# A change to a kernel

A Trainium2 kernel in Tile. Each change is traced through the code before it is run; then its result is given, and at the end why.

## The inputs

From the reference program:

~~~python
kernel_name = 'mk_flamingo_gated_d1_seqx_r4_b3d528'
~~~

The reference program's inputs, by name, type and shape:

~~~text
x: float32 [4, 512, 256]
ctx_1024: float32 [4, 512, 256]
g_xattn: float32 [1]
g_ffn: float32 [1]
L0_xattn_W_kv: float32 [256, 512]
L0_xattn_W_q: float32 [256, 256]
L0_xattn_W_proj: float32 [256, 256]
L0_xattn_b_proj: float32 [256]
L0_ffn_gate_w: float32 [8, 256]
L0_ffn_w_up: float32 [8, 768, 256]
L0_ffn_w_down: float32 [8, 256, 384]
L0_ffn_sg_gate: float32 [384, 256]
L0_ffn_sg_up: float32 [384, 256]
L0_ffn_sg_down: float32 [256, 384]
~~~

## The kernel

This version passes the check below.

~~~python
from contextlib import ExitStack
from itertools import islice
import concourse.bass as bass
import concourse.tile as tile
from concourse import mybir
from concourse.masks import make_identity
from concourse._compat import with_exitstack
F32 = mybir.dt.float32
FR = mybir.dt.float32r
BF = mybir.dt.bfloat16
I32 = mybir.dt.int32
U32 = mybir.dt.uint32
AF = mybir.ActivationFunctionType
ALU = mybir.AluOpType
AX = mybir.AxisListType
ENG = mybir.EngineType
PSUM = bass.MemoryType.PSUM
DRAM = bass.MemoryType.DRAM
P = 128
B, S, D = 4, 512, 256
H, HD = 16, 16
NT = S // P
GH = 4
NG = H // GH
E, F = 8, 384
N = B * S
RG = N + P
ROWS = E * RG + P
NSLOT = (2 * N) // P + E - 1
HT = S // 2
NB = {"mx": 3, "st": 2, "av": 1, "ms": 2}
LEAD = 24
STG = 5
RC = (0,)
RH = (0,)
TAIL = [2, 0, 2, 2, 2, 2, 1, 0, 0, 0, 0, 0, 1, 1, 1, 1, 1, 1, 0, 1, 1]
TURN = 3
LNB = 4
WARM = 60
D_POW, D_XN, D_LO, D_RK, D_MT, D_AVS, D_FIN, D_SIDE, D_LT, RATE = 2, 1, 3, 4, 2, 3, 5, 6, 2, 1.4
FEW = (2 * N) // P + E // 2
@with_exitstack
def kernel_body(
    ctx: ExitStack,
    tc: tile.TileContext,
    x: bass.AP,
    memT: bass.AP,
    g_x: bass.AP,
    g_f: bass.AP,
    wkv: bass.AP,
    wq: bass.AP,
    wp: bass.AP,
    bp: bass.AP,
    gateT: bass.AP,
    upT: bass.AP,
    dnT: bass.AP,
    sguT: bass.AP,
    sdT: bass.AP,
    out: bass.AP,
):
    nc = tc.nc
    class InOrder:
        def __init__(self, eng):
            self.eng = eng
        def __getattr__(self, name):
            f = getattr(self.eng, name)
            def call(*a, **k):
                i = f(*a, **k)
                tc.keep_in_program_order(i)
                return i
            return call
    tensor, scalar, vector = InOrder(nc.tensor), nc.scalar, nc.vector
    acts, vecs, gps = InOrder(nc.scalar), InOrder(nc.vector), InOrder(nc.gpsimd)
    const = ctx.enter_context(tc.tile_pool(name="const", bufs=1))
    dram = ctx.enter_context(tc.tile_pool(name="dram", bufs=1, space=DRAM))
    psum = ctx.enter_context(tc.tile_pool(name="psum", bufs=2, space=PSUM))
    def bank(tag, name):
        return psum.tile([P, 512], F32, tag=tag, name=name, bufs=NB[tag])
    def split(hi, lo, src, spare=None):
        if spare is not None:
            scalar.copy(spare, src)
        scalar.copy(hi, src)
        if spare is not None:
            nc.gpsimd.tensor_tensor(lo, spare, hi.bitcast(F32), ALU.subtract)
        else:
            vector.tensor_tensor(lo, src, hi.bitcast(F32), ALU.subtract)
    def part(hi, lo, src, eng, act=None):
        (act or scalar).copy(hi, src)
        eng.tensor_tensor(lo, src, hi.bitcast(F32), ALU.subtract)
    def mm3(ps, lh, ll, rh, rl, n, pause=0):
        k = 0
        for c in range(n):
            for a, r in ((lh, rh), (lh, rl), (ll, rh)):
                tensor.matmul(ps, a(c), r(c), start=(k == 0), stop=(k == 3 * n - 1))
                k += 1
                if pause and k % pause == 0 and k < 3 * n:
                    yield True
    def run(*gens):
        for g in gens:
            for _ in g:
                pass
    def chain(*gens):
        for g in gens:
            yield from g
    def idle(n):
        for _ in range(n):
            yield
    shx = ctx.enter_context(ExitStack())
    shp = shx.enter_context(tc.tile_pool(name="shp", bufs=1, side="right"))
    late = ExitStack()
    lp1 = late.enter_context(tc.tile_pool(name="lp1", bufs=1, side="right"))
    att = ExitStack()
    aw = att.enter_context(tc.tile_pool(name="aw", bufs=1))
    ap2 = att.enter_context(tc.tile_pool(name="ap2", bufs=2))
    ident = const.tile([P, P], F32, name="ident")
    make_identity(nc, ident)
    mhalf = const.tile([P, 1], F32, name="mhalf")
    nc.gpsimd.memset(mhalf, -0.5)
    WU = 2 * 2 * F
    WD = 3 * D
    sh = shp.tile([P, WU + WD], FR, name="sh")
    sl = shp.tile([P, WU + WD], FR, name="sl")
    wh = aw.tile([P, 2, 3 * D], FR, name="wh")
    wl = aw.tile([P, 2, 3 * D], FR, name="wl")
    ph = lp1.tile([P, 2, D], FR, name="ph")
    pl = lp1.tile([P, 2, D], FR, name="pl")
    gh = lp1.tile([P, 2, E], FR, name="gh")
    gl = lp1.tile([P, 2, E], FR, name="gl")
    tg = const.tile([P, 2], F32, name="tg")
    tgx = tg[:, 0:1]
    tgf = tg[:, 1:2]
    tgb = lp1.tile([P, D], F32, name="tgb")
    meta = const.tile([1, 2 * NSLOT + 1], I32, name="meta")
    rows_d = dram.tile([ROWS, 2], F32, name="rows_d")
    xn_d = dram.tile([RG, D], F32, name="xn_d")
    xt_d = [dram.tile([P, 2, 2, S], F32, name=f"xt_d{b}") for b in range(B)]
    x1_d = [dram.tile([P, NT, D], F32, name=f"x1_d{b}") for b in range(B)]
    state, early = {}, {}
    xin, cin, xtt, attns, dds = {}, {}, {}, {}, {}
    scatters = []
    wait = mybir.DependencyInfo(mybir.DependencyClass.Sync, mybir.DependencyReason.DATA)
    def load_x(b):
        xt = lp1.tile([P, NT, D], F32, tag="xt", name=f"xt_{b}", bufs=3)
        for i in range(2):
            InOrder(nc.sync).dma_start(
                out=xt[:, 2 * i : 2 * i + 2, :], in_=x[b, i * HT : (i + 1) * HT].rearrange("(t p) d -> p t d", p=P)
            )
        xin[b] = xt
    def load_c(b):
        ch = aw.tile([P, 2, S], FR, tag="ch", name=f"ch_{b}")
        cl = aw.tile([P, 2, S], FR, tag="cl", name=f"cl_{b}")
        ct = aw.tile([P, 2, S], F32, tag="ct", name=f"ct_{b}")
        InOrder(nc.sync).dma_start(out=ct, in_=memT[b].rearrange("(c p) n -> p c n", p=P))
        cin[b] = ch, cl, ct
    def load_w(src, nm, eng=None):
        w = src.shape[1]
        st = ap2.tile([P, 2, D], F32, tag="spare", name=f"w_{nm}", bufs=3)
        InOrder(eng or nc.sync).dma_start(out=st[:, :, :w], in_=src.rearrange("(c p) f -> p c f", p=P))
        return st[:, :, :w]
    def moments(xs, nm):
        st = lp1.tile([P, NT, 6], F32, tag="ln_st", name=f"lnst_{nm}", bufs=2)
        mv = lp1.tile([P, NT, 2], F32, tag="ln_mv", name=f"lnmv_{nm}", bufs=LNB)
        for t in range(NT):
            vecs.bn_stats(st[:, t, :], xs(t))
            if t:
                vecs.bn_aggr(mv[:, t - 1, :], st[:, t - 1, :])
            yield
        vecs.bn_aggr(mv[:, NT - 1, :], st[:, NT - 1, :])
        y = lp1.tile([P, NT], F32, tag="ln_y", name=f"lny_{nm}", bufs=LNB)
        gps.tensor_scalar(y, mv[:, :, 1], 1e-5, None, ALU.add)
        gps.tensor_tensor(y, y, mhalf.to_broadcast([P, NT]), ALU.pow)
        h = lp1.tile([P, NT], F32, tag="ln_h", name=f"lnh_{nm}", bufs=LNB)
        gps.tensor_tensor(h, mv[:, :, 0], y, ALU.mult)
        gps.tensor_scalar(h, h, -1.0, None, ALU.mult)
        early[nm] = h, y
    def layernorm(xs, outs, nm, vec, pool):
        st = lp1.tile([P, NT, 6], F32, tag="ln_st", name=f"lnst_{nm}", bufs=2)
        mv = lp1.tile([P, NT, 2], F32, tag="ln_mv", name=f"lnmv_{nm}", bufs=LNB)
        for t in range(NT):
            vec.bn_stats(st[:, t, :], xs(t))
            vec.bn_aggr(mv[:, t, :], st[:, t, :])
        y = lp1.tile([P, NT], F32, tag="ln_y", name=f"lny_{nm}", bufs=LNB)
        pool.tensor_scalar(y, mv[:, :, 1], 1e-5, None, ALU.add)
        pool.tensor_tensor(y, y, mhalf.to_broadcast([P, NT]), ALU.pow)
        yield
        for t in range(NT):
            vec.tensor_scalar(outs(t), xs(t), mv[:, t, 0:1], y[:, t : t + 1], ALU.subtract, ALU.mult)
    def spare(nm, on):
        return ap2.tile([P, S], F32, tag="spare", name=f"spare_{nm}", bufs=3) if on else None
    def halves_of(hi, lo, src, nm, relief):
        if relief:
            sp = spare(nm, True)
            acts.copy(sp, src)
            acts.copy(hi, src)
            nc.gpsimd.tensor_tensor(lo, sp, hi.bitcast(F32), ALU.subtract)
            yield
        else:
            acts.copy(hi, src)
            yield True
            vecs.tensor_tensor(lo, src, hi.bitcast(F32), ALU.subtract)
    def transposed(src, hi, lo, nm, paced=True):
        for c in range(2):
            ps = bank("ms", f"tp_{nm}_{c}")
            for t in range(NT):
                tensor.transpose(ps[:, t * P : (t + 1) * P], src(t, c), ident)
            if paced:
                yield from halves_of(hi[:, c, :], lo[:, c, :], ps, f"{nm}_{c}", c in RC)
            else:
                split(hi[:, c, :], lo[:, c, :], ps)
                yield
    vext, qst, kst = [], [], []
    for i in range(2):
        vext.append(aw.tile([P, NT, H, 32], F32, name=f"vext{i}"))
    for i in range(3):
        qst.append(aw.tile([P, 2, 2, S], FR, name=f"qst{i}"))
        kst.append(aw.tile([P, 2, S], FR, name=f"kst{i}"))
    def fill_stacks(i, eng):
        eng.memset(qst[i].bitcast(F32), 0.0)
        eng.memset(kst[i].bitcast(F32), 1.0)
    def fill_vext(i):
        gps.memset(vext[i][:, :, :, HD:32], 0.0)
        gps.memset(vext[i][:, :, :, HD : HD + 1], 1.0)
    def prep_c(b):
        ch, cl, ct = cin[b]
        for c in range(2):
            part(ch[:, c], cl[:, c], ct[:, c], nc.gpsimd, acts)
            yield
    def shift(b):
        gps.tensor_tensor(xin[b], xin[b], tgb.unsqueeze(1).to_broadcast([P, NT, D]), ALU.add)
    def norm(xs, outs, nm):
        if nm not in early:
            yield from moments(xs, nm)
            yield D_POW
        h, y = early[nm]
        for t in range(NT):
            acts.activation(outs(t), xs(t), AF.Identity, bias=h[:, t : t + 1], scale=y[:, t : t + 1])
            yield
        yield D_XN
    def prep_x(b):
        xt = xin[b]
        xn = aw.tile([P, NT, D], F32, tag="xn", name=f"xn_{b}")
        yield from norm(lambda t: xt[:, t, :], lambda t: xn[:, t, :], f"a{b}")
        nc.gpsimd.tensor_tensor(xt, xt, tgb.unsqueeze(1).to_broadcast([P, NT, D]), ALU.add)
        th = aw.tile([P, 2, S], FR, tag="th", name=f"th_{b}")
        tl = aw.tile([P, 2, S], FR, tag="tl", name=f"tl_{b}")
        xtt[b] = th, tl
        yield from transposed(lambda t, c: xn[:, t, c * P : (c + 1) * P], th, tl, f"x{b}")
        yield D_LO
    def values(b):
        ch, cl, _ = cin[b]
        for t in range(NT):
            ps = bank("ms", f"v_{b}_{t}")
            yield from mm3(
                ps[:, 0:D],
                lambda c: ch[:, c, t * P : (t + 1) * P],
                lambda c: cl[:, c, t * P : (t + 1) * P],
                lambda c: wh[:, c, 2 * D : 3 * D],
                lambda c: wl[:, c, 2 * D : 3 * D],
                2,
                3,
            )
            acts.copy(vext[b % 2][:, t, :, 0:HD], ps[:, 0:D].rearrange("p (h d) -> p h d", d=HD))
            yield
    def heads(n, sides=(1, 0), pinned=None, queue=None):
        b, j = n // 2, n % 2
        for side in sides:
            hi, lo = cin[b][:2] if side else xtt[b]
            ps = bank("ms" if n else "st", f"p_{n}_{side}")
            c0 = side * D + j * P
            yield from mm3(
                ps,
                lambda c: wh[:, c, c0 : c0 + P],
                lambda c: wl[:, c, c0 : c0 + P],
                lambda c: hi[:, c, :],
                lambda c: lo[:, c, :],
                2,
                2,
            )
            hl = ap2.tile([P, 2, S], FR, tag="hl", name=f"hl_{n}_{side}")
            if pinned:
                part(hl[:, 0, :], hl[:, 1, :], ps, *pinned)
            else:
                yield from halves_of(hl[:, 0, :], hl[:, 1, :], ps, f"h{n}_{side}", n > 1 and side in RH)
            dd = dram.tile([8, 48, S], F32, name=f"dd_{n}_{side}")
            dds[n, side] = dd
            for k, o in ((0, 0), (1, 0), (2, 1)) if side == 0 else ((0, 0), (2, 0), (1, 1)):
                (queue or nc.sync).dma_start(out=dd[:, k * HD : (k + 1) * HD], in_=hl[:, o, :].bitcast(F32))
            yield
    def stack(gg, sides=(1, 0), queue=None):
        n, o = gg // 2, GH * (gg % 2)
        q = qst[gg % 3].bitcast(F32)
        k = kst[gg % 3].bitcast(F32)
        for side in sides:
            src = dds[n, side][o : o + GH].rearrange("(i t) r n -> t r i n", t=2)
            for t in range(2):
                r = slice(64 * t, 64 * t + 48)
                (queue or nc.sync).dma_start(out=k[r] if side else q[r, :, t, :], in_=src[t])
    def maxima(groups):
        def finish(gg, mx):
            mps = bank("ms", f"mt_{gg}")
            tensor.transpose(mps[0 : GH * NT, 0:P], mx.rearrange("p h t -> p (h t)"), ident)
            mt = ap2.tile([GH * NT, P], FR, tag="mt", name=f"mtn_{gg}")
            acts.activation(mt, mps[0 : GH * NT, 0:P], AF.Copy, scale=-1.0)
            nc.sync.dma_start(out=qst[gg % 3].bitcast(F32)[P - 1 : P], in_=mt.bitcast(F32))
        prev = None
        for gg in groups:
            q, k = qst[gg % 3], kst[gg % 3]
            mx = ap2.tile([P, GH, NT], F32, tag="mx", name=f"mx_{gg}")
            for i in range(GH):
                for t in range(NT):
                    if prev is not None and (i, t) == (0, D_MT):
                        finish(*prev)
                        prev = None
                    ps = bank("mx", f"s_{gg}_{i}_{t}")
                    tensor.matmul(
                        ps,
                        q[0 : P - 1, i // 2, i % 2, t * P : (t + 1) * P],
                        k[0 : P - 1, i // 2, :],
                        start=True,
                        stop=True,
                    )
                    vecs.tensor_reduce(mx[:, i, t : t + 1], ps, AX.X, ALU.max)
                    yield
            prev = (gg, mx)
        for _ in range(D_MT):
            yield
        finish(*prev)
    def exact(gg):
        b, g = gg // NG, gg % NG
        q, k = qst[gg % 3], kst[gg % 3]
        if g == 0:
            attns[b] = lp1.tile([P, NT, D], F32, tag="attn", name=f"attn_{b}")
        av = None
        def avs(kt, et):
            for i in range(GH):
                tensor.matmul(
                    av[32 * i : 32 * i + 32, :],
                    vext[b % 2][:, kt, GH * g + i, :],
                    et[:, i, :],
                    start=(kt == 0),
                    stop=(kt == NT - 1),
                )
        prev = None
        for kt in range(NT):
            et = ap2.tile([P, GH, S], F32, tag="et", name=f"et_{gg}_{kt}")
            for i in range(GH):
                u = NT * kt + i
                if gg > 0 and u == D_AVS:
                    state["avs"]()
                if gg > 0 and u == D_FIN:
                    state["fin"]()
                more = gg == B * NG - 1 or (gg == B * NG - 2 and kt >= 2)
                ps = bank("mx" if more and i % 2 else "st", f"st_{gg}_{kt}_{i}")
                tensor.matmul(
                    ps, k[:, i // 2, kt * P : (kt + 1) * P], q[:, i // 2, i % 2, :], start=True, stop=True
                )
                acts.activation(et[:, i, :], ps, AF.Exp, scale=0.25)
                if i == 1:
                    if kt > 0:
                        if kt == 1:
                            av = bank("av", f"av_{gg}")
                        avs(kt - 1, prev)
                    elif gg > 0:
                        state["av"]()
                yield
            prev = et
        def last_av():
            avs(NT - 1, prev)
        def copy_av():
            av_s = ap2.tile([P, S], F32, tag="avs", name=f"avs_{gg}")
            acts.copy(av_s, av)
            state["av_s"] = av_s
        def fin():
            attn = attns[b]
            av_s = state["av_s"]
            ps = bank("ms", f"avt_{gg}")
            for t in range(NT):
                tensor.transpose(ps[:, t * P : (t + 1) * P], av_s[:, t * P : (t + 1) * P], ident)
            pv = ps.rearrange("p (n d) -> p n d", d=32)
            rc = ap2.tile([P, NT * GH], F32, tag="rc", name=f"rc_{gg}")
            vecs.reciprocal(rc, pv[:, :, HD])
            vecs.tensor_tensor(
                attn[:, :, g * 64 : (g + 1) * 64].rearrange("p t (h d) -> p t h d", d=HD),
                pv[:, :, 0:HD].rearrange("p (t h) d -> p t h d", t=NT),
                rc.rearrange("p (t h) -> p t h", t=NT).unsqueeze(3).to_broadcast([P, NT, GH, HD]),
                ALU.mult,
            )
        state["av"] = last_av
        state["avs"] = copy_av
        state["fin"] = fin
    def post(b):
        relief = b < B - 1
        acts_, vecs_ = (acts, vecs) if relief else (scalar, vector)
        attn = attns[b]
        x1 = xin[b]
        ah = lp1.tile([P, 2, S], FR, tag="ah", name=f"ah_{b}")
        al = lp1.tile([P, 2, S], FR, tag="al", name=f"al_{b}")
        yield from transposed(lambda t, c: attn[:, t, c * P : (c + 1) * P], ah, al, f"o{b}", relief)
        yield D_LO
        for t in range(NT):
            ps = bank("ms", f"o_{b}_{t}")
            yield from mm3(
                ps[:, 0:D],
                lambda c: ah[:, c, t * P : (t + 1) * P],
                lambda c: al[:, c, t * P : (t + 1) * P],
                lambda c: ph[:, c, :],
                lambda c: pl[:, c, :],
                2,
                3,
            )
            vecs_.scalar_tensor_tensor(x1[:, t, :], ps[:, 0:D], tgx, x1[:, t, :], ALU.mult, ALU.add)
            yield
        nc.sync.dma_start(out=x1_d[b], in_=x1)
        rt = lp1.tile([P, NT, D], F32, tag="rt", name=f"rt_{b}")
        if relief:
            yield from norm(lambda t: x1[:, t, :], lambda t: rt[:, t, :], f"f{b}")
        else:
            run(layernorm(lambda t: x1[:, t, :], lambda t: rt[:, t, :], f"f{b}", vector, nc.gpsimd))
        nc.sync.dma_start(out=xn_d[b * S : (b + 1) * S, :].rearrange("(t p) d -> p t d", p=P), in_=rt)
        ent = lp1.tile([P, NT, 2, 2], F32, tag="ent", name=f"ent_{b}")
        nc.gpsimd.iota(ent.bitcast(I32)[:, :, :, 0], pattern=[[P, NT], [0, 2]], base=b * S, channel_multiplier=1)
        if not relief:
            yield
        xh = lp1.tile([P, 2, 2, S], FR, tag="xh", name=f"xh_{b}")
        yield from transposed(lambda t, c: rt[:, t, c * P : (c + 1) * P], xh[:, 0], xh[:, 1], f"f{b}", relief)
        nc.sync.dma_start(out=xt_d[b], in_=xh.bitcast(F32))
        yield D_LO
        ps = bank("ms", f"lg_{b}")
        yield from mm3(
            ps[0:E, :],
            lambda c: gh[:, c, :],
            lambda c: gl[:, c, :],
            lambda c: xh[:, 0, c, :],
            lambda c: xh[:, 1, c, :],
            2,
            2,
        )
        ls = lp1.tile([E, S], F32, tag="ls", name=f"ls_{b}")
        acts_.copy(ls, ps[0:E, :])
        yield D_LT
        lt = bank("ms", f"lt_{b}")
        for t in range(NT):
            tensor.transpose(lt[:, t * E : (t + 1) * E], ls[:, t * P : (t + 1) * P], ident[0:E, 0:E])
        lg = lp1.tile([P, NT, E], F32, tag="lg", name=f"lgs_{b}")
        vecs_.tensor_copy(lg.rearrange("p t e -> p (t e)"), lt[:, 0 : NT * E])
        v8 = lp1.tile([P, NT, 8], F32, tag="v8", name=f"v8_{b}")
        i8 = lp1.tile([P, NT, 8], U32, tag="i8", name=f"i8_{b}")
        for t in range(NT):
            vecs_.max(v8[:, t, :], lg[:, t, :])
            vecs_.max_index(i8[:, t, :], v8[:, t, :], lg[:, t, :])
            if t == 1:
                yield
        yield
        ix = lp1.tile([P, NT, 2], F32, tag="ix", name=f"ix_{b}")
        vecs_.tensor_copy(ix, i8[:, :, 0:2])
        oh = lp1.tile([P, NT, 2, E], F32, tag="oh", name=f"oh_{b}")
        for c in range(2):
            vecs_.tensor_tensor(
                oh[:, :, c, :],
                iota8.unsqueeze(1).to_broadcast([P, NT, E]),
                ix[:, :, c].unsqueeze(2).to_broadcast([P, NT, E]),
                ALU.is_equal,
            )
        yield
        mb = lp1.tile([P, NT, E], BF, tag="mb", name=f"mb_{b}")
        vecs_.tensor_tensor(mb, oh[:, :, 0, :], oh[:, :, 1, :], ALU.add)
        for t in range(NT):
            i = b * NT + t
            vecs_.tensor_tensor(macc[:, i + 1, :], macc[:, i, :], mb[:, t, :], ALU.add)
        sm = lp1.tile([P, 3, NT], F32, tag="sm", name=f"sm_{b}")
        vecs_.tensor_tensor(sm[:, 0, :], v8[:, :, 1], v8[:, :, 0], ALU.subtract)
        acts_.activation(sm[:, 1, :], sm[:, 0, :], AF.Exp)
        yield D_RK
        rp = bank("ms", f"rk_{b}")
        tensor.matmul(rp[:, 0 : NT * E], tri, mb.rearrange("p t e -> p (t e)"), start=True, stop=False)
        tensor.matmul(
            rp[:, 0 : NT * E],
            ones_bf,
            macc[:, b * NT : (b + 1) * NT, :].rearrange("p t e -> p (t e)"),
            start=False,
            stop=True,
        )
        vecs_.tensor_scalar(sm[:, 2, :], sm[:, 1, :], 1.0, None, ALU.add)
        vecs_.reciprocal(sm[:, 0, :], sm[:, 2, :])
        vecs_.tensor_scalar(ent[:, :, 0, 1], sm[:, 0, :], tgf, None, ALU.mult)
        vecs_.tensor_tensor(ent[:, :, 1, 1], ent[:, :, 0, 1], sm[:, 1, :], ALU.mult)
        rk = lp1.tile([P, NT, E], F32, tag="rk", name=f"rks_{b}")
        vecs_.tensor_tensor(
            rk,
            rp[:, 0 : NT * E].rearrange("p (t e) -> p t e", e=E),
            ebase.unsqueeze(1).to_broadcast([P, NT, E]),
            ALU.add,
        )
        vecs_.tensor_tensor(oh, oh, rk.unsqueeze(2).to_broadcast([P, NT, 2, E]), ALU.mult)
        df = lp1.tile([P, NT, 2], F32, tag="df", name=f"df_{b}")
        vecs_.tensor_reduce(df, oh, AX.X, ALU.add)
        di = lp1.tile([P, NT, 2], I32, tag="di", name=f"di_{b}")
        vecs_.tensor_copy(di, df)
        for t in range(NT):
            for c in range(2):
                i = nc.gpsimd.indirect_dma_start(
                    out=rows_d,
                    out_offset=bass.IndirectOffsetOnAxis(ap=di[:, t, c : c + 1].bitcast(U32), axis=0),
                    in_=ent[:, t, c, :],
                    in_offset=None,
                    bounds_check=ROWS - 1,
                    oob_is_err=True,
                )
                tc.add_manual_dep(i.ins, state["pad"].ins.name, wait, reason="rows are filled once the pads lie there")
                tc.declare_no_dep(i.ins, group="rows", reason="no two scatters write the same row")
                tc.add_to_no_dep_group("rows", i.ins)
                scatters.append(i)
    def slot_table():
        cp = bank("ms", "cnt")
        tensor.matmul(cp[:, 0:E], ones_bf, macc[:, B * NT, :], start=True, stop=True)
        ci = lp1.tile([1, E], I32, name="ci")
        vector.tensor_scalar(ci, cp[0:1, 0:E], float(P - 1), None, ALU.add)
        cj = lp1.tile([1, E], I32, name="cj")
        vector.tensor_scalar(cj, ci, 7, None, ALU.logical_shift_right)
        nt = lp1.tile([1, E], F32, name="nt")
        vector.tensor_copy(nt, cj)
        cum = lp1.tile([1, E], F32, name="cum")
        vector.tensor_copy(cum, nt)
        for e in range(1, E):
            vector.tensor_tensor(cum[:, e : e + 1], cum[:, e - 1 : e], nt[:, e : e + 1], ALU.add)
        done = lp1.tile([1, NSLOT, E], F32, name="done")
        vector.tensor_tensor(done, cum.unsqueeze(1).to_broadcast([1, NSLOT, E]), slots, ALU.is_le)
        es = lp1.tile([1, NSLOT], F32, name="es")
        vector.tensor_reduce(es, done, AX.X, ALU.add)
        vector.tensor_tensor(done, done, nt.unsqueeze(1).to_broadcast([1, NSLOT, E]), ALU.mult)
        sb = lp1.tile([1, NSLOT], F32, name="sb")
        vector.tensor_reduce(sb, done, AX.X, ALU.add)
        vector.tensor_tensor(sb, slots[:, :, 0], sb, ALU.subtract)
        vector.tensor_scalar(sb, sb, float(P), None, ALU.mult)
        vector.scalar_tensor_tensor(sb, es, float(RG), sb, ALU.mult, ALU.add)
        vector.tensor_scalar(meta[:, 0:NSLOT], sb, float(E * RG), None, ALU.min)
        vector.tensor_copy(meta[:, 2 * NSLOT : 2 * NSLOT + 1], cum[:, E - 1 : E])
        vector.tensor_scalar(meta[:, NSLOT : 2 * NSLOT], es, float(E - 1), None, ALU.min)
        yield
    wk, wv, wq_ = slice(D, 2 * D), slice(2 * D, 3 * D), slice(0, D)
    ones_bf = const.tile([P, P], BF, name="ones_bf")
    vecs.memset(ones_bf, 1.0)
    ps = bank("ms", "warm")
    for _ in range(WARM):
        tensor.matmul(ps[:, 0:P], ones_bf, ones_bf, start=True, stop=True)
    load_x(0)
    stk = load_w(wkv[:, 0:D], "k")
    load_c(0)
    stq = load_w(wq, "q")
    load_x(1)
    stv = load_w(wkv[:, D : 2 * D], "v")
    load_x(2)
    sync = InOrder(nc.sync)
    sync.dma_start(out=tg[:, 0:1], in_=g_x.rearrange("(o c) -> o c", o=1).to_broadcast([P, 1]))
    sync.dma_start(out=tg[:, 1:2], in_=g_f.rearrange("(o c) -> o c", o=1).to_broadcast([P, 1]))
    sync.dma_start(out=tgb, in_=bp.rearrange("(o c) -> o c", o=1).to_broadcast([P, D]))
    fill_stacks(0, gps)
    xt = xin[0]
    xn = aw.tile([P, NT, D], F32, tag="xn", name="xn_0")
    ln = layernorm(lambda t: xt[:, t, :], lambda t: xn[:, t, :], "a0", vecs, gps)
    next(ln)
    part(wh[:, :, wk], wl[:, :, wk], stk, vecs, acts)
    run(ln)
    ch, cl, ct = cin[0]
    for c in range(2):
        part(ch[:, c], cl[:, c], ct[:, c], gps, acts)
    part(wh[:, :, wq_], wl[:, :, wq_], stq, vecs, acts)
    th = aw.tile([P, 2, S], FR, tag="th", name="th_0")
    tl = aw.tile([P, 2, S], FR, tag="tl", name="tl_0")
    xtt[0] = th, tl
    for c in range(2):
        ps = bank("ms", f"tp_x0_{c}")
        for t in range(NT):
            tensor.transpose(ps[:, t * P : (t + 1) * P], xn[:, t, c * P : (c + 1) * P], ident)
        part(th[:, c], tl[:, c], ps, vecs, acts)
    run(heads(0, (1,), (vecs, acts), sync), heads(0, (0,), (vecs, acts), sync))
    stack(0, (1, 0), sync)
    fill_stacks(1, gps)
    acts.activation(tg, tg, AF.Tanh)
    part(wh[:, :, wv], wl[:, :, wv], stv, vecs, acts)
    vecs.tensor_scalar(tgb, tgb, tgx, None, ALU.mult)
    run(moments(lambda t: xin[1][:, t, :], "a1"))
    fill_vext(0)
    stack(1, (1, 0), sync)
    fill_stacks(2, gps)
    shift(0)
    fill_vext(1)
    run(moments(lambda t: xin[2][:, t, :], "a2"))
    tri = const.tile([P, P], BF, name="tri")
    gps.affine_select(
        tri, ones_bf, pattern=[[1, P]], compare_op=ALU.is_gt, fill=0.0, base=0, channel_multiplier=-1
    )
    iota8 = lp1.tile([P, E], F32, name="iota8")
    gps.iota(iota8, pattern=[[1, E]], base=0, channel_multiplier=0, allow_small_or_imprecise_dtypes=True)
    ebase = lp1.tile([P, E], F32, name="ebase")
    gps.iota(ebase, pattern=[[RG, E]], base=0, channel_multiplier=0, allow_small_or_imprecise_dtypes=True)
    slots = lp1.tile([1, NSLOT, E], F32, name="slots")
    gps.iota(
        slots, pattern=[[1, NSLOT], [0, E]], base=0, channel_multiplier=0, allow_small_or_imprecise_dtypes=True
    )
    macc = lp1.tile([P, B * NT + 1, E], BF, name="macc")
    gps.memset(macc[:, 0, :], 0.0)
    def rest_of_start():
        stp, stg = load_w(wp, "p"), load_w(gateT, "g")
        yield 3
        part(ph, pl, stp, nc.gpsimd, acts)
        yield
        part(gh, gl, stg, nc.gpsimd, acts)
        yield
        nblk = ROWS // P
        zero = ap2.tile([P, D], F32, tag="avs", name="zero")
        nc.gpsimd.memset(zero, 0.0)
        nc.gpsimd.dma_start(out=out[N : N + P, :], in_=zero)
        nc.gpsimd.dma_start(out=xn_d[N : N + P, :], in_=zero)
        pad = ap2.tile([P, nblk, 2], I32, tag="avs", name="pad")
        nc.gpsimd.memset(pad, 0)
        nc.gpsimd.iota(pad[:, :, 0], pattern=[[1, nblk]], base=0, channel_multiplier=nblk)
        yield 2
        vecs.tensor_scalar(pad[:, :, 0], pad[:, :, 0], P - 1, None, ALU.bitwise_and)
        vecs.tensor_scalar(pad[:, :, 0], pad[:, :, 0], N, None, ALU.bitwise_or)
        state["pad"] = nc.gpsimd.dma_start(out=rows_d.rearrange("(p a) c -> p a c", p=P), in_=pad.bitcast(F32))
        yield 2
    def shared_weights():
        pieces = [(sguT, c * P, k * F, F) for c in range(2) for k in range(2)]
        pieces += [(sdT, f * P, 0, D) for f in range(3)]
        o = 0
        prev = None
        for src, r, c, w in pieces + [(None, 0, 0, 0)]:
            if src is not None:
                st = ap2.tile([P, F], F32, tag="sst", name=f"sst_{o}")
                nc.sync.dma_start(out=st[:, :w], in_=src[r : r + P, c : c + w])
            if prev:
                po, pw, ps = prev
                part(sh[:, po : po + pw], sl[:, po : po + pw], ps[:, :pw], nc.gpsimd, acts)
            if src is not None:
                prev = o, w, st
            o += w
            yield 3
    class Turns:
        def __init__(self):
            self.now, self.open, self.chains, self.credit = 0, None, [], 0
        def add(self, *gens, first=False):
            c = [chain(*gens), self.now]
            self.chains.insert(0 if first else len(self.chains), c)
            return c
        def turn(self):
            self.now += 1
            self.credit = min(self.credit + RATE, 2)
            due = [c for c in self.chains if c[1] <= self.now]
            if self.open:
                due = [self.open]
            while due and self.credit >= 1:
                self.take(due.pop(0))
                self.credit -= 1
                if self.open:
                    break
        def take(self, c):
            r = next(c[0], "end")
            self.open = c if r is True else None
            if r == "end":
                self.chains.remove(c)
            else:
                c[1] = self.now + 1 + (0 if r is True else r or 0)
        def finish(self, c):
            while c in self.chains:
                self.take(self.open or c)
    turns = Turns()
    first = turns.add(values(0), heads(1))
    m = maxima(range(B * NG))
    for k in range(LEAD):
        next(m)
        turns.turn()
    turns.finish(first)
    load_c(1)
    stack(2)
    posts = [post(b) for b in range(B)]
    sides = {0: chain(rest_of_start(), shared_weights()), 1: posts[0], 2: posts[1], 3: posts[2]}
    for gg in range(B * NG):
        b, g = gg // NG, gg % NG
        if g == 0:
            if b + 1 < B:
                pc = turns.add(prep_c(b + 1), first=True)
                px = turns.add(prep_x(b + 1), heads(2 * b + 2), values(b + 1), heads(2 * b + 3), first=True)
            n_side = 0
        for k, _ in enumerate(exact(gg)):
            next(m, None)
            turns.turn()
            if g == 0 and k == D_SIDE:
                if gg:
                    turns.finish(side)
                side = turns.add(sides[b])
        if g == 2 and b + 1 < B:
            assert dds.get((2 * b + 2, 0)) is not None, "heads are late"
        if g == 3:
            if b + 1 < B:
                turns.finish(pc)
                turns.finish(px)
            if b + 1 == B:
                turns.finish(side)
            if b + 2 < B:
                load_c(b + 2)
                if b:
                    load_x(b + 2)
        if gg + 3 < B * NG:
            stack(gg + 3)
    class Item:
        pass
    def half_item(b, h):
        it = Item()
        it.nm = f"{b}{h}"
        it.ps = {}
        tok = slice(h * HT, (h + 1) * HT)
        def load_():
            it.xs = shp.tile([P, 2, 2, HT], FR, tag="xs", name=f"xs_{it.nm}", bufs=2)
            nc.sync.dma_start(out=it.xs.bitcast(F32), in_=xt_d[b][:, :, :, tok])
            it.x1 = shp.tile([P, 2, D], F32, tag="x1s", name=f"x1s_{it.nm}", bufs=2)
            nc.sync.dma_start(out=it.x1, in_=x1_d[b][:, 2 * h : 2 * h + 2, :])
        def up_(f):
            ps = bank("mx", f"gu_{it.nm}_{f}")
            for k in range(2):
                def w(t, c):
                    o = (2 * c + k) * F + f * P
                    return t[:, o : o + P]
                run(mm3(
                    ps[:, k * HT : (k + 1) * HT],
                    lambda c: w(sh, c),
                    lambda c: w(sl, c),
                    lambda c: it.xs[:, 0, c, :],
                    lambda c: it.xs[:, 1, c, :],
                    2,
                ))
            it.ps[f] = ps
        def gate_(f):
            ps = it.ps.pop(f)
            if f == 0:
                it.fh = fp.tile([P, 3, HT], FR, tag="fh", name=f"fh_{it.nm}")
                it.fl = fp.tile([P, 3, HT], FR, tag="fl", name=f"fl_{it.nm}")
            sg = fp.tile([P, HT], F32, tag="sg", name=f"sg_{it.nm}_{f}")
            scalar.activation(sg, ps[:, 0:HT], AF.Silu)
            hh = fp.tile([P, HT], F32, tag="hh", name=f"hh_{it.nm}_{f}")
            vector.tensor_tensor(hh, sg, ps[:, HT : 2 * HT], ALU.mult)
            scalar.copy(it.fh[:, f, :], hh)
            vector.tensor_tensor(it.fl[:, f, :], hh, it.fh[:, f, :].bitcast(F32), ALU.subtract)
        def down_(t):
            yp = bank("st", f"ys_{it.nm}_{t}")
            run(mm3(
                yp[:, 0:D],
                lambda f: it.fh[:, f, t * P : (t + 1) * P],
                lambda f: it.fl[:, f, t * P : (t + 1) * P],
                lambda f: sh[:, WU + f * D : WU + (f + 1) * D],
                lambda f: sl[:, WU + f * D : WU + (f + 1) * D],
                3,
            ))
            vector.scalar_tensor_tensor(it.x1[:, t, :], yp[:, 0:D], tgf, it.x1[:, t, :], ALU.mult, ALU.add)
            if t == 1:
                o = b * S + h * HT
                nc.sync.dma_start(out=out[o : o + HT, :].rearrange("(t p) d -> p t d", p=P), in_=it.x1)
        it.load, it.up, it.gate, it.down = load_, up_, gate_, down_
        return it
    def routed_item(s):
        it = Item()
        it.nm = f"r{s}"
        def load_():
            r0 = nc.values_load(meta[0:1, s : s + 1], engines=[ENG.SP], min_val=0, max_val=ROWS - P, skip_runtime_bounds_check_because="slot_table() keeps it in range")
            it.ent = fp.tile([P, 2], F32, tag="ent", name=f"ent_{it.nm}", bufs=6)
            i = nc.sync.dma_start(out=it.ent, in_=rows_d[bass.ds(r0, P), :])
            for j in scatters:
                tc.add_manual_dep(i.ins, j.ins.name, wait, reason="the list is complete")
            it.xg = fp.tile([P, D], F32, tag="xg", name=f"xg_{it.nm}", bufs=3)
            nc.gpsimd.indirect_dma_start(
                out=it.xg,
                out_offset=None,
                in_=xn_d,
                in_offset=bass.IndirectOffsetOnAxis(ap=it.ent[:, 0:1].bitcast(U32), axis=0),
                bounds_check=RG - 1,
                oob_is_err=True,
            )
        def expert():
            it.e = nc.values_load(
                meta[0:1, NSLOT + s : NSLOT + s + 1],
                engines=[ENG.PE],
                min_val=0,
                max_val=E - 1,
                skip_runtime_bounds_check_because="slot_table() keeps it in range",
            )
        def turn():
            tp = bank("ms", f"xt_{it.nm}")
            for c in range(2):
                tensor.transpose(tp[:, c * P : (c + 1) * P], it.xg[:, c * P : (c + 1) * P], ident)
            it.gx = shp.tile([P, 2, D], FR, tag="xs", name=f"gx_{it.nm}", bufs=2)
            split(it.gx[:, 0, :], it.gx[:, 1, :], tp[:, 0:D])
        def dyn(w, o, n):
            return w[:, bass.ds(it.e, 1), o : o + n].rearrange("p a f -> p (a f)")
        it.load = load_
        it.expert = expert
        it.turn = turn
        it.xh = lambda c: it.gx[:, 0, c * P : (c + 1) * P]
        it.xl = lambda c: it.gx[:, 1, c * P : (c + 1) * P]
        it.uh = lambda c, k: dyn(uh, (2 * c + k) * F, F)
        it.ul = lambda c, k: dyn(ul, (2 * c + k) * F, F)
        it.dw = lambda f, n: dw[:, bass.ds(it.e, 1), f, 0:n, :].rearrange("p a n d -> p (a n d)")
        def store(yp):
            yy = shp.tile([P, 2, D], F32, tag="x1s", name=f"yy_{it.nm}", bufs=2)
            y0, ys = yy[:, 0, :], yy[:, 1, :]
            scalar.activation(y0, yp[:, D : 2 * D], AF.Copy, scale=it.ent[:, 1:2])
            vector.scalar_tensor_tensor(ys, yp[:, 0:D], it.ent[:, 1:2], y0, ALU.mult, ALU.add)
            nc.gpsimd.indirect_dma_start(
                out=out,
                out_offset=bass.IndirectOffsetOnAxis(ap=it.ent[:, 0:1].bitcast(U32), axis=0),
                in_=ys,
                in_offset=None,
                bounds_check=RG - 1,
                oob_is_err=True,
                compute_op=ALU.add,
            )
        it.store = store
        return it
    def up(it):
        gp = bank("mx", f"g_{it.nm}")
        upp = bank("st", f"u_{it.nm}")
        for ps, k in ((gp, 0), (upp, 1)):
            run(mm3(ps[:, 0:F], it.xh, it.xl, lambda c: it.uh(c, k), lambda c: it.ul(c, k), 2))
        it.gu = gp, upp
    def gate(it):
        gp, upp = it.gu
        sg = fp.tile([P, F], F32, tag="sg", name=f"sg_{it.nm}")
        scalar.activation(sg, gp[:, 0:F], AF.Silu)
        it.hh = fp.tile([P, F], F32, tag="hh", name=f"hh_{it.nm}")
        vector.tensor_tensor(it.hh, sg, upp[:, 0:F], ALU.mult)
    def turn_h(it):
        tp = bank("ms", f"h_{it.nm}")
        for f in range(3):
            tensor.transpose(tp[:, f * P : (f + 1) * P], it.hh[:, f * P : (f + 1) * P], ident)
        it.fh = fp.tile([P, F], FR, tag="fh", name=f"fh_{it.nm}")
        it.fl = fp.tile([P, F], FR, tag="fl", name=f"fl_{it.nm}")
        split(it.fh, it.fl, tp[:, 0:F])
    def down(it):
        yp = bank("av", f"y_{it.nm}")
        for f in range(3):
            fs = slice(f * P, (f + 1) * P)
            tensor.matmul(yp, it.fh[:, fs], it.dw(f, 2), start=(f == 0), stop=(f == 2))
            if f < 2:
                tensor.matmul(yp[:, 0:D], it.fl[:, fs], it.dw(f, 1), start=False, stop=False)
                if f == 1:
                    fs = slice(2 * P, 3 * P)
                    tensor.matmul(yp[:, 0:D], it.fl[:, fs], it.dw(2, 1), start=False, stop=False)
        it.store(yp)
    halves = [half_item(b, h) for b in range(B) for h in range(2)]
    items = [routed_item(s) for s in range(NSLOT)]
    halves[0].load()
    halves[1].load()
    halves[0].up(0)
    state["av"]()
    halves[0].up(1)
    state["avs"]()
    state["fin"]()
    att.close()
    ew = ctx.enter_context(tc.tile_pool(name="ew", bufs=1, reuse_waits="tile"))
    fp = ctx.enter_context(tc.tile_pool(name="fp", bufs=2, reuse_waits="tile"))
    uh = ew.tile([P, E, WU], FR, name="uh")
    ul = ew.tile([P, E, WU], FR, name="ul")
    def pieces(kind):
        for e in range(E):
            for o in range(0, WU, F) if kind == "up" else range(3):
                st = fp.tile([P, F], F32, tag="stg", name=f"st_{kind}{e}_{o}", bufs=STG)
                state["turn"] = (state.get("turn", 0) + 1) % TURN
                eng = nc.gpsimd if state["turn"] == 0 else vector
                if kind == "up":
                    c, k = o // (2 * F), o % (2 * F)
                    nc.sync.dma_start(out=st, in_=upT[c * P : (c + 1) * P, e, k : k + F])
                    part(uh[:, e, o : o + F], ul[:, e, o : o + F], st, eng)
                else:
                    nc.sync.dma_start(out=st[:, :D], in_=dnT[e, o * P : (o + 1) * P, :])
                    part(dw[:, e, o, 0, :], dw[:, e, o, 1, :], st[:, :D], eng)
                yield
    halves[0].gate(0)
    halves[0].gate(1)
    tail = chain(posts[B - 1], slot_table())
    conv = pieces("up")
    done = set()
    def routed(what, j):
        if 0 <= j < len(items) and (what, j) not in done:
            done.add((what, j))
            f = {"up": up, "gate": gate, "turn_h": turn_h, "down": down}.get(what)
            if f is None:
                getattr(items[j], what)()
            else:
                f(items[j])
    units = []
    for i in range(len(halves) + 1):
        if i < len(halves):
            units += [(i, "up", f) for f in range(3)]
        if i:
            units += [(i - 1, "down", t) for t in range(2)]
    for step, (i, what, j) in enumerate(units[2:]):
        it = halves[i]
        if what == "up":
            it.up(j)
            it.gate(j)
            if j == 0 and i >= 1 and i + 1 < len(halves):
                halves[i + 1].load()
        else:
            it.down(j)
        for _ in range(TAIL[step] if step < len(TAIL) else 0):
            with tc.high_priority():
                next(tail, None)
        if step == len(TAIL):
            run(tail)
            late.close()
            dwp = ctx.enter_context(tc.tile_pool(name="dwp", bufs=1, reuse_waits="tile", side="right"))
            dw = dwp.tile([P, E, 3, 2, D], FR, name="dw")
            conv = chain(conv, pieces("down"))
            with tc.high_priority():
                for k in range(3):
                    routed("load", k)
        if (i, what, j) == (len(halves) - 1, "up", 2):
            routed("expert", 0)
            routed("turn", 0)
        for _ in islice(conv, 2):
            pass
    run(conv)
    def slots_of(lo, hi):
        for i in range(lo - 3, hi):
            for what, k in (
                ("turn_h", 0),
                ("load", 3),
                ("turn", 2),
                ("up", 1),
                ("gate", 1),
                ("expert", 2),
                ("down", 0),
            ):
                if i + k < hi:
                    routed(what, i + k)
    slots_of(0, FEW)
    rows = nc.values_load(meta[0:1, 2 * NSLOT : 2 * NSLOT + 1], min_val=0, max_val=NSLOT, skip_runtime_bounds_check_because="slot_table() keeps it in range")
    with tc.If(rows > FEW):
        slots_of(FEW, NSLOT)
def layout(inputs):
    import numpy as np
    n = {k: np.asarray(v) for k, v in inputs.items()}
    return {
        "x": n["x"],
        "memT": n["ctx_1024"].transpose(0, 2, 1),
        "g_x": n["g_xattn"],
        "g_f": n["g_ffn"],
        "wkv": n["L0_xattn_W_kv"],
        "wq": n["L0_xattn_W_q"],
        "wp": n["L0_xattn_W_proj"],
        "bp": n["L0_xattn_b_proj"],
        "gateT": n["L0_ffn_gate_w"].T,
        "upT": n["L0_ffn_w_up"].transpose(2, 0, 1),
        "dnT": n["L0_ffn_w_down"].transpose(0, 2, 1),
        "sguT": np.concatenate([n["L0_ffn_sg_gate"], n["L0_ffn_sg_up"]], axis=0).T,
        "sdT": n["L0_ffn_sg_down"].T,
    }
def kernel(**inputs):
    import numpy as np
    import concourse.bacc as bacc
    from concourse.bass_utils import run_bass_kernel_spmd
    nc = bacc.Bacc("TRN2", target_bir_lowering=False, num_devices=1)
    arrays, args = {}, []
    for name, a in layout(inputs).items():
        a = np.ascontiguousarray(a)
        arrays[f"in_{name}_dram"] = a
        args.append(nc.dram_tensor(f"in_{name}_dram", a.shape, mybir.dt.from_np(a.dtype), kind="ExternalInput").ap())
    args.append(nc.dram_tensor("out_0_dram", (RG, D), F32, kind="ExternalOutput").ap())
    with tile.TileContext(nc) as tc:
        kernel_body(tc, *args)
    r = run_bass_kernel_spmd(nc, [arrays], core_ids=[0])
    return r.results[0]["out_0_dram"][:N].reshape(B, S, D)
~~~

## The check

Each version is built for the chip and then run in the instruction-level simulator with its race detector on. The run must end, and the outputs must be finite and agree with the reference within bounds. A version can fail by a data race, a semaphore race, a deadlock, NaN or inf, wrong values, a read of memory that it has not written, or a refusal by the build. The simulator fills memory that was never written with NaN and refuses most reads of bytes that still belong to an earlier tile. Tile gives a tile its slot at its first write; tiles of one tag take their slots in the order in which the code first writes them, while other ready work may be reordered; a deadlock over slots is found when the kernel is built.

## Change 1, to the kernel above

~~~diff
--- before.py
+++ after.py
@@ -37,7 +37,7 @@
 TURN = 3
 LNB = 4
 WARM = 60
-D_POW, D_XN, D_LO, D_RK, D_MT, D_AVS, D_FIN, D_SIDE, D_LT, RATE = 2, 1, 3, 4, 2, 3, 5, 6, 2, 1.4
+D_POW, D_XN, D_LO, D_RK, D_MT, D_AVS, D_FIN, D_SIDE, D_LT, RATE = 2, 1, 3, 4, 2, 3, 5, 6, 2, 1.3
 FEW = (2 * N) // P + E // 2
 @with_exitstack
 def kernel_body(
@@ -674,21 +674,20 @@
     load_c(1)
     stack(2)
     posts = [post(b) for b in range(B)]
-    sides = {0: chain(rest_of_start(), shared_weights()), 1: posts[0], 2: posts[1], 3: posts[2]}
+    def until(u):
+        while turns.now < u:
+            yield u - turns.now - 1
+    later = [g for b in range(B - 1) for g in (until(LEAD + NG * NT * NT * (b + 1) + D_SIDE), posts[b])]
+    side = turns.add(rest_of_start(), shared_weights(), *later)
     for gg in range(B * NG):
         b, g = gg // NG, gg % NG
         if g == 0:
             if b + 1 < B:
                 pc = turns.add(prep_c(b + 1), first=True)
                 px = turns.add(prep_x(b + 1), heads(2 * b + 2), values(b + 1), heads(2 * b + 3), first=True)
-            n_side = 0
         for k, _ in enumerate(exact(gg)):
             next(m, None)
             turns.turn()
-            if g == 0 and k == D_SIDE:
-                if gg:
-                    turns.finish(side)
-                side = turns.add(sides[b])
         if g == 2 and b + 1 < B:
             assert dds.get((2 * b + 2, 0)) is not None, "heads are late"
         if g == 3:
~~~

### Trace

1. Hunks in order.
 - `RATE` goes 1.4 -> 1.3, so `turns` hands out fewer steps. Only tracing order is touched.
 - The dict `sides` becomes one chain: `rest_of_start()`, `shared_weights()`, then `until(u), posts[b]` for b = 0..2. It is added once, before the gg loop.
 - The in-loop block at `g == 0 and k == D_SIDE` goes. With it go `turns.finish(side)` at gg = 4, 8, 12 and the three later `turns.add(sides[b])` calls; `n_side` was unused.
 - No shape, tag or bank changes. What moves is the program order of instructions that touch `attn`, `xt`, `spare`, `avs` and `ms`.

2. Is `until` sound? It yields `u - now - 1`, and `take` sets `c[1] = now + 1 + r = u`. An integer 1 is not `True`, so no chain is left open. `turns` is bound before the generator runs. For b = 0, u = 24 + 64 + 6 = 94. Turn 94 follows k = 5 of gg = 4, and `state["fin"]()` for gg = 3 is traced at u == D_FIN = 5, just before that turn. So `attn_0` is complete in program order before `post(0)` may start. This lower bound holds.

3. Is there still an upper bound? The old `finish(side)` drained `shared_weights` at gg = 4, k = 6, whatever had been reached. Now the only remaining `finish(side)` is `if b + 1 == B`. The start of `post(0)` therefore depends on how fast the chain advances.

4. Work ahead of `post(0)`: `rest_of_start` yields 3, 0, 0, 2, 2 (5 takes). `shared_weights` loops over 7 pieces plus `(None, ...)`, each with `yield 3` (8 takes). So 13 takes come first, and each shared take is at least 4 turns after the one before.

5. Credit at turn 24: `values(0)` costs 8 takes, `heads(1)` 8 and the end 1, at one per turn. Then the queue is empty, and credit stands at the cap of 2. At gg = 0 the order of chains is px, pc, side. `due = [self.open]` allows one take in a turn that begins open, and a take that opens breaks the loop.

6. Turns by hand, batch 0.
 - T25: px 1, pc 1, credit 0. T26-T28: px only, credit .3, .6, .9.
 - T29: px yields D_XN, pc 2. T30: pc ends. T31, T32: the px transposes, the second opening.
 - T33: px yields D_LO, due T37. T34: side take 1 (due T38).
 - T37-T43: `heads(2)` holds the turns. T44: px closes with credit 1 left, side take 2.
 - T45-T52: `values(1)`, alternately opening and closing, always first in the list. T53-T59: `heads(3)`.
 - T60: px, then side take 3. T61: px ends. T62: take 4. T65: take 5.
 - From there the spacing governs: take 6 at T68, then T72, T76, T80, T84, and take 11 at T88, due again T92.

 At T88 two `shared_weights` takes are still missing. Even with no competition, take 13 would fall at T96 and `post(0)` at T100.

7. Batch 1 begins at T89, with px(2) and pc(2) inserted in front.
 - T89: px, pc. T90-T92: px, one credit each. T93: px, pc. T94: pc ends with .3 left.
 - T95: px c = 0. T96: px c = 1 opens. T97: D_LO, due T101.
 - T98: side take 12, due T102.
 - T101-T107: `heads(4)`. T108: px closes, then side take 13, due T112.
 - T109: px opens in `values(2)`.

 So by the end of T109 `post(0)` has traced nothing.

8. Which buffer needs `post(0)` earlier? `attns[b] = lp1.tile([P, NT, D], F32, tag="attn", ...)` sits in `lp1`, with `bufs=1`. The tile `attn_1` gets its slot at its first write, the `vecs.tensor_tensor(attn[:, :, g * 64 ...` in `fin` of gg = 4. That is traced in `exact(5)` at u = 5, before turn 24 + 64 + 16 + 6 = 110. The slot becomes free only when every reader of `attn_0` is done, and those readers are the transposes `attn[:, t, c * P ...]` of `post(0)`, traced from T112 on.

9. Could the scheduler pull those transposes forward? `tensor = InOrder(nc.tensor)` calls `keep_in_program_order` for each one, and `vecs` is wrapped likewise. So PE must first issue what is traced between T110 and `post(0)`. Among it are `maxima` matmuls: `m` has 256 score steps and is near step 110, so each turn adds one into `bank("mx", ...)`, with 3 slots. Each of these banks is released by `vecs.tensor_reduce(mx[...])`, which stands behind the blocked `vecs` write of `attn_1`. After at most three more score tiles PE needs a bank that VectorE cannot free. Is T112 near enough to slip under that limit? At T112 px is still first with `values(2)` (T109-T116), then `heads(5)` (T117-T123). The side gets no turn until about T124, some 14 score tiles later. The cycle closes: the `attn_1` write -> transposes of `post(0)` -> earlier PE matmuls -> `mx` reduces -> the `attn_1` write.

10. Did the former code avoid this? At gg = 4, k = 6 (T95) it drained the first part and added `posts[0]`. The D_LO gap of px(2) around T98-T99 gave it two takes, which issue both groups of transposes (c = 0, then c = 1 up to its `yield True`), before T110. The removed `finish` was the line that secured this order.

11. Other places. `xt_3` reuses the slot of `xt_0`, which `post(0)` also reads; delay adds a second possible cycle through `moments` of `a3`, later than the first. The `spare` tag: `w_p` and `w_g` are written at T34 and converted at T44 and T60. Spares `x1_0` and `h2_0` come at T31 and T43, `h3_0` at T59. Three slots, in write order x1_0, p, g, h2_0, h3_0: `h2_0` takes the slot of `x1_0`, already consumed. At T59 `h3_0` needs a free slot, and `p` has its part traced at T44, earlier on ACT. That closes. The assert "heads are late" at gg = 6 sees `dds[4, 0]`, set at T108, so it does not fire.

12. Weighing: the guard for the earliest start holds, but the latest start is no longer enforced. The turn count puts `post(0)` well past T110, while `attn` has one slot and both engines are pinned. The cycle exists on every schedule and is likely found during slot allocation at build, ahead of any numerical result. The forecast is a deadlock.

Verdict before the run: it deadlocks (chance of passing: 5 in 100).

### Result

The version deadlocked.

~~~text
DeadlockException: Deadlock detected!
Tile ent_1_2858 (needed by I-2859, InstIota from kernel.py::421) is waiting for a slot of tag 'ent' of pool 'lp1' (bufs=1); all of that tag's slots are held by ent_0_1921.
Tile attn_1_1177 (needed by I-1428, InstTensorTensor from kernel.py::68) is waiting for a slot of tag 'attn' of pool 'lp1' (bufs=1); all of that tag's slots are held by attn_0_478.
Tile s_7_0_0_1469 (needed by I-1470, InstMatmult from kernel.py::68) is waiting for a slot of tag 'mx' of pool 'psum' (bufs=3); all of that tag's slots are held by s_6_3_1_1437, s_6_3_2_1447, s_6_3_3_1457.
If the tiles on a line above must be live at the same time, raise bufs= for their tag or give some of them another tag.
  line 967, in kernel: with tile.TileContext(nc) as tc:
~~~

## Trying a fix

Steps 8 to 10 found it: attn_1_1177 waits for attn_0_478, while s_7_0_0_1469 waits for the three mx banks s_6_3_1 to s_6_3_3. The deleted turns.finish(side) is the trigger. Each post needs a latest start again; ent_1_2858 waiting on ent_0_1921 is the same lateness.

~~~diff
--- before.py
+++ after.py
@@ -678,4 +678,6 @@
         while turns.now < u:
             yield u - turns.now - 1
+        state["posts"] = state.get("posts", 0) + 1
+        yield
     later = [g for b in range(B - 1) for g in (until(LEAD + NG * NT * NT * (b + 1) + D_SIDE), posts[b])]
     side = turns.add(rest_of_start(), shared_weights(), *later)
@@ -689,4 +691,7 @@
             next(m, None)
             turns.turn()
+            if gg and g == 0 and k == D_SIDE:
+                while state.get("posts", 0) < b:
+                    turns.take(turns.open or side)
         if g == 2 and b + 1 < B:
             assert dds.get((2 * b + 2, 0)) is not None, "heads are late"
~~~

At turn 95 the loop traces the two missing shared_weights takes and passes until. Both transpose groups of post(0) then fall at T98 and T99, before the attn_1 write. At T159 and T223 the chain is drained likewise, so ent follows its scatters. The risk is RATE 1.3: heads(6) must set its dds entry before stack(12) at T184, and the count gives T181. The single chain and the rate stay, so passing is likely. Chance of passing: 88 in 100.

The patched version passed the check.

The run confirms that the version builds and passes with the single chain and `RATE` 1.3 kept; the turn numbers themselves were not printed by it, and it was not run on a chip. The try's T181 recounts to T184: `post(0)` and `post(1)` hold turns open in between, so the side 0 entry of `heads(6)` is set in the last turn before `stack(12)` is called, and no turn is spare. The patch cures the fault. It puts the deleted drain back in another form and so gives up fully free pacing: at turns 95, 159 and 223 leftover work is traced in one burst. The `ent` line did not need a drain of its own. In the single chain `post(1)` always follows the scatters of `post(0)`, and `ent_1` waits only because the cycle keeps those scatters from being issued. A second `attn` slot is another place to mend, untried.

## Why change 1 failed

`attn` is allocated in `lp1` with `bufs=1`, and `InOrder` pins PE and VectorE to tracing order. So the last reader of each `attn` tile has to be traced before the next tile's first write, or at most as far behind it as the free `mx` banks allow. `Turns` only paces that order. Before the change, `turns.finish(side)` fixed a latest turn for it by emptying the earlier side work first.

On a chip. The build stops while the instructions are being ordered, so no program exists and nothing reaches a chip.

The trace in hindsight. The forecast was right. Steps 6 to 9 decided it: the turn table to T124, set against the `attn_1` write before turn 110. The trace did not foresee the `ent` line, which adds no new cause. Step 10's account of the former code also recounts: at `RATE` 1.4 the transposes fall at T98 and T99. Step 11's possible second cycle through `xt_3` is not named by the message; the patched version builds without it, though it keeps the same `xt` slots.

To carry over. When a change to a trace-time pacing scheme drops a forced drain, count the turn at which each single-slot tile's last reader is traced and compare it with the next tile's first write, when the engines involved are pinned to program order.
